# A change to a kernel

A Trainium2 kernel in raw Bass. Each change is traced through the code before it is run; then its result is given, and at the end why.

## The inputs

From the reference program:

~~~python
kernel_name = 'mk_early_fusion_embed_d2_tok_img768_r4_f2d255'
~~~

The reference program's inputs, by name, type and shape:

~~~text
x: float32 [4, 3, 512, 192]
x_txt: int32 [4, 128]
L0_tok_freq_bands: float32 [6]
L0_tok_W: float32 [192, 6912]
L0_txt_emb: float32 [8000, 192]
L0_txt_norm_w: float32 [2, 192]
L0_txt_in_proj_w: float32 [2, 192, 768]
L0_txt_conv_w: float32 [2, 384, 1, 4]
L0_txt_conv_b: float32 [2, 384]
L0_txt_x_proj_w: float32 [2, 384, 44]
L0_txt_dt_proj_w: float32 [2, 12, 384]
L0_txt_dt_proj_b: float32 [2, 384]
L0_txt_A_log: float32 [2, 384, 16]
L0_txt_D: float32 [2, 384]
L0_txt_out_proj_w: float32 [2, 384, 192]
L0_attn_w_qkv: float32 [576, 192]
L0_attn_b_qkv: float32 [576]
L0_attn_w_proj: float32 [192, 192]
L0_attn_b_proj: float32 [192]
L0_attn_projection: float32 [64, 16]
L0_ffn_Wqkv: float32 [192, 576]
L0_ffn_Wproj: float32 [192, 192]
L0_ffn_Wrouter: float32 [192, 8]
L0_ffn_W1: float32 [8, 192, 768]
L0_ffn_W2: float32 [8, 768, 192]
L0_ffn_ln1_g: float32 [192]
L0_ffn_ln1_b: float32 [192]
L0_ffn_ln2_g: float32 [192]
L0_ffn_ln2_b: float32 [192]
L1_attn_w_qkv: float32 [192, 576]
L1_attn_w_proj: float32 [192, 192]
L1_attn_b_proj: float32 [192]
L1_attn_fir_short_w: float32 [12, 16, 3]
L1_attn_fir_long_w: float32 [12, 16, 7]
L1_attn_mix: float32 [12, 12]
L1_attn_w_prune: float32 [192, 60]
L1_attn_b_prune: float32 [60]
L1_attn_w_g1: float32 [192, 192]
L1_attn_b_g1: float32 [192]
L1_attn_w_g2: float32 [192, 12]
L1_attn_b_g2: float32 [12]
L1_attn_w_id: float32 [192, 192]
L1_attn_id_static_logit: float32 [12]
L1_attn_w_idgate: float32 [192, 12]
L1_attn_b_idgate: float32 [12]
L1_ffn_gate_w: float32 [192, 8]
L1_ffn_gate_b: float32 [8]
L1_ffn_w1: float32 [8, 192, 768]
L1_ffn_b1: float32 [8, 768]
L1_ffn_w2: float32 [8, 768, 192]
L1_ffn_b2: float32 [8, 192]
~~~

## The kernel

This version passes the check below. Parts that the changes do not touch are left out, as marked.

~~~python
import math
from contextlib import ExitStack
import concourse.bass as bass
from concourse import mybir
F32 = mybir.dt.float32
I32 = mybir.dt.int32
BF16 = mybir.dt.bfloat16
ALU = mybir.AluOpType
ACT = mybir.ActivationFunctionType
AX = mybir.AxisListType
B = 4
NI = 512
# ... lines 13 to 19 left out
H = 12
# ... lines 21 to 25 left out
class InOrder:
    def __init__(self, eng, own, per_turn=0):
        self.eng, self.own, self.per_turn, self.base, self.n = eng, own, per_turn, 0, 0
    def turn(self, i, before=0):
        self.base, self.n = i * self.per_turn + before, 0
    def step(self, ins):
        ins.then_inc(self.own, 1)
        self.n += 1
        self.eng.wait_ge(self.own, self.base + self.n)
    def announce(self, ins, sem, value):
        ins.then_inc(sem, 1)
        self.eng.wait_ge(sem, value)
# ... lines 38 to 40 left out
    def sem_step(self):
        self.eng.sem_inc(self.own, 1)
        self.n += 1
    def wait(self):
        self.eng.wait_ge(self.own, self.base + self.n)
    def ended(self):
        assert self.n == self.per_turn, (self.n, self.per_turn)
class Ring:
    def __init__(self, eng, banks, filled, taken, per_turn):
        self.eng, self.banks, self.filled, self.taken, self.per_turn = eng, banks, filled, taken, per_turn
        self.base, self.n = 0, 0
    def turn(self, i, before=0):
        assert before or self.n in (0, self.per_turn), (self.n, self.per_turn)
        self.base, self.n = i * self.per_turn + before, 0
    def restart(self, i, before=0):
        self.turn(i, before)
        self.eng.wait_ge(self.taken, self.base + len(self.banks))
    def bank(self):
        return self.banks[self.n % len(self.banks)]
    def free(self):
        self.eng.wait_ge(self.taken, self.base + self.n + 1)
# ... lines 62 to 65 left out
    def arrived(self, n=None):
        self.eng.wait_ge(self.taken, self.base + len(self.banks) + (self.n if n is None else n))
    def get(self):
        self.eng.wait_ge(self.filled, self.base + self.n + 1)
# ... lines 70 to 73 left out
    def done(self):
        self.eng.wait_ge(self.taken, self.base + len(self.banks) + self.n)
    def ended(self):
        assert self.n == self.per_turn, (self.n, self.per_turn)
class Memory:
# ... lines 79 to 87 left out
    def sbuf(self, name, shape, dt=F32):
        return self.stack.enter_context(self.nc.sbuf_tensor(f"{self.stage}_{name}", shape, dt))
# ... lines 90 to 94 left out
    def sems(self, *names):
        return [self.sem(n) for n in names]
# ... lines 97 to 105 left out
def image_embedding(nc, h, io):
    with Memory(nc, "img") as m:
# ... lines 108 to 117 left out
        (w_in, x_in0, x_in1, x_free, turns_ready, turns_free, rest_ready, folded_ready, rest_free,
         feat_ready, feat_free, out_ready, out_free, dve_own, pool_own) = m.sems(
# ... lines 120 to 122 left out
        w_parts = m.sems("w_part0", "w_part1", "w_part2")
        KPART = KTILES // len(w_parts)
        with nc.Block() as block:
            @block.sync
            def _(sp):
                sp.dma_start(freq[:, :], io["freq"]).then_inc(w_in, 16)
                sp.dma_start(shift[:, :], io["sincos_shift"]).then_inc(w_in, 16)
                with sp.Fori(0, B // 2) as bb:
                    for half in range(2):
                        for c in range(JC):
                            n = half * JC + c
                            sp.wait_ge(x_free, bb * (2 * JC) + n + 1)
                            sp.dma_start(x[:, n % 2, :], io["x"][bass.ds(bb * (2 * JC) + n, 1)].rearrange("o p n -> p (o n)")).then_inc(x_in[n % 2], 16)
# ... lines 136 to 181 left out
            def _(act):
                act.sem_inc(rest_free, 2)
                for part, arrived in enumerate(w_parts):
                    act.dma_start(w[:, part * KPART:(part + 1) * KPART, :], io["tok_w"][:, part * KPART:(part + 1) * KPART, :]).then_inc(arrived, 16)
# ... lines 186 to 229 left out
FT = DI // P
# ... lines 231 to 237 left out
TXT = B * NT
NO_PAST = 200.0
def text_embedding(nc, h, ident, io):
    with Memory(nc, "txt") as m:
# ... lines 242 to 244 left out
        rows = m.sbuf("rows", [P, B], I32)
# ... lines 246 to 277 left out
        state = m.sbuf("state", [P, 2, FT, TXT])
        read = m.sbuf("read", [P, 2, FT, TXT])
        c_row = m.sbuf("c_row", [P, 2, TXT])
        bank = m.psum("bank", [P, 8, 512])
        XNT, XR, RES, XDB, DT, BN, CN, Y, OUT = 0, 2, 5, 0, 5, (0, 1), (5, 6), 2, 0
        (ids_in, fixed_in, weights_in, weights_free, rows_ready, x_in, padding, xn_ready, xnT_psum, xnT_ready, xz_psum,
         xz_taken, conv_ready, u_ready, xd_psum, xd_ready, dt_psum, e_ready, rate_ready, delta_ready, exponent_ready,
         decay_ready, scanned, c_ready, bc_psum, stack_ready, pick_ready, read_ready, read_free, y_ready, out_psum, x_ready,
         dve_own, act_own, square_ready, root_ready, a_log_ready, z_ready, w_ready, ln_ready) = m.sems(*(
# ... lines 287 to 292 left out
        with nc.Block() as block:
# ... lines 294 to 308 left out
            def _(pool):
# ... lines 310 to 314 left out
                for b in range(B):
                    nc.gpsimd.indirect_dma_start(out=h[:, b * TB + TB - 1, :], out_offset=None, in_=io["emb"],
                                                 in_offset=bass.IndirectOffsetOnAxis(ap=rows[:, b:b + 1], axis=0)).then_inc(x_in, 16)
# ... lines 318 to 326 left out
            def _(dve):
# ... lines 328 to 333 left out
                nc.vector.tensor_copy(rows[:, :], idf[:, :]).then_inc(rows_ready, 1)
# ... lines 335 to 337 left out
                with dve.Fori(0, LAYERS) as l:
# ... lines 339 to 387 left out
                    dve.wait_ge(u_ready, l * FT + FT)
# ... lines 389 to 421 left out
            def _(act):
# ... lines 423 to 428 left out
                with act.Fori(0, LAYERS) as l:
# ... lines 430 to 439 left out
                    for f in range(FT):
                        act.wait_ge(conv_ready, l * FT + f + 1)
                        nc.scalar.activation(u[:, f, :], conv[:, f, :], ACT.Silu, bias=par[:, f, CONV_B:CONV_B + 1]).then_inc(u_ready, 1)
# ... lines 443 to 458 left out
            def _(pe):
# ... lines 460 to 462 left out
                with pe.Fori(0, LAYERS) as l:
# ... lines 464 to 474 left out
                    for f in range(FT):
                        pe.wait_ge(u_ready, l * FT + f + 1)
# ... lines 477 to 523 left out
def norm_rows(nc, dve, own, z, src, b, dst=None):
    dst = dst or (lambda s: z.xn[:, s, :])
# ... lines 526 to 535 left out
    for s in range(TB):
        nc.vector.tensor_scalar(dst(s), src(s), z.mv[:, s, 0:1], z.rstd[:, s:s + 1], ALU.subtract, ALU.mult).then_inc(z.xn_ready, 1)
# ... lines 538 to 548 left out
def copy_transposed(nc, bank, xT, ready, scale=None, shift=None):
    for k in range(2):
        for src, dst in ((bank[0:CH, k, :], xT[0:CH, k, 0:4 * P]), (bank[0:CH, 2, k * P:(k + 1) * P], xT[0:CH, k, 4 * P:])):
# ... lines 552 to 556 left out
def fill(nc, pool, sem, pairs):
# ... lines 558 to 561 left out
def load(sp, pairs, sem):
    for dst, src in pairs:
# ... lines 564 to 567 left out
GH = H // 2
PAIRS = H // 2
DV = D + 1
PAIR = 2 * DV
# ... lines 572 to 574 left out
def performer(nc, h, ident, io):
    with Memory(nc, "perf") as m:
# ... lines 577 to 589 left out
        bank = m.psum("bank", [P, 8, 512])
        banks = (3, 4, 5, 6, 7)
        (loaded, set_up, filled, taken, attn_ready, aT_psum, aT_ready, h_ready, dve_own) = m.sems(
            *"loaded set_up filled taken attn_ready aT_psum aT_ready h_ready dve_own".split())
        pairs = ((w, io["perf_w"]), (wp, io["perf_wp"]), (feat, io["perf_feat"]))
# ... lines 595 to 597 left out
        with nc.Block() as block:
# ... lines 599 to 605 left out
            def _(dve):
# ... lines 607 to 612 left out
                with dve.Fori(0, B) as b:
# ... lines 614 to 633 left out
                    for part in range(2):
                        src = ring.get()
                        got = of_three(src)
# ... lines 637 to 640 left out
                    for s in range(TB):
                        for part in range(2):
                            src = ring.get()
                            got = of_three(src)[:, :, 0:PAIR].rearrange("p j (g c) -> p j g c", g=2)
# ... lines 645 to 737 left out
def attention_operands(nc, h, x1, v, qk_rows, ident, io):
    with Memory(nc, "qk") as m:
# ... lines 740 to 746 left out
        bank = m.psum("bank", [P, 8, 512])
        banks = (3, 4, 5, 6, 7)
        (loaded, set_up, filled, taken, stored, dve_own) = m.sems(*"loaded set_up filled taken stored dve_own".split())
        pairs = ((wqk, io["att_wqk"]), (wv, io["att_wv"]), (ln, io["att_ln"]))
# ... lines 751 to 844 left out
    at, n = {("rows", 0): ROW_UNITS}, ROW_UNITS
# ... lines 846 to 858 left out
    at, n = {}, 0
# ... lines 860 to 871 left out
def softmax_attention(nc, x1, v, qk_rows, ident, io):
    exp_at, top_at = exp_counts(), top_counts()
    with Memory(nc, "att") as m:
# ... lines 875 to 887 left out
        bank = m.psum("bank", [P, 8, 512])
        exp_banks, top_banks, OUT = (0, 1, 2), (3, 4, 5), 6
        (loaded, set_up, top_filled, top_taken, exp_filled, exp_taken, times_v_done, sums_ready, sums_used, placed_ready, attn_ready,
         ones_ready, dve_own) = m.sems(
            *("loaded set_up top_filled top_taken exp_filled exp_taken times_v_done sums_ready sums_used placed_ready attn_ready "
              "ones_ready dve_own").split())
        lot_in = m.sems(*(f"lot_in{i}" for i in range(LOTS)))
# ... lines 895 to 901 left out
        with nc.Block() as block:
            @block.sync
            def _(sp):
                load(sp, ((wp, io["att_wp"]),), loaded)
                for g in range(LOTS_ALL):
# ... lines 907 to 909 left out
                    for i, buf in enumerate((q, k)):
                        for at, pair in enumerate(STACK):
                            src = qk_rows[(b * 2 + i) * PARTS + pair[i], lot * LOT * D:(lot + 1) * LOT * D, :]
                            sp.dma_start(buf[at * D:(at + 1) * D, heads_of(g), :], src.rearrange("(h d) n -> d h n", d=D)).then_inc(lot_in[lot], 16)
# ... lines 914 to 917 left out
            def _(dve):
# ... lines 919 to 930 left out
                def place(g):
                    ring.done()
                    own.step(nc.vector.tensor_reduce(negmax[:, :], peak[:, :, :, :].rearrange("p j s c -> p (j s) c"), AX.X, ALU.max, negate=True))
                    if g >= 2:
                        dve.wait_ge(exp_filled, exp_at["rows", g - 2])
                    cols = [placed[:, g % 2, :, p] for p in range(PARTS)]
                    split_bf16(nc, own, negmax[:, :], cols, rest[:, :]).then_inc(placed_ready, 1)
                def normalize(g):
# ... lines 939 to 941 left out
                    for s0, s1 in ((0, 4), (4, TB)):
                        got = by_token(ring.get(), s1 - s0)
# ... lines 944 to 967 left out
            def _(act):
# ... lines 969 to 978 left out
                def rows(g):
# ... lines 980 to 1116 left out
def route_tokens(nc, name, k, src, share, table, x_rows, weights, weights_in, ident, ln, io):
    slots = slots_for(k)
    with Memory(nc, f"{name}_route") as m:
# ... lines 1120 to 1123 left out
        before = m.sbuf("before", [P, E, E])
# ... lines 1125 to 1146 left out
        bank = m.psum("bank", [P, 8, 512])
        LOGITS, EARLIER, TOTAL = 3, 0, 1
        (loaded, set_up, blank_in, home_ready, logits_psum, gap_ready, exp_ready, chosen_ready, counted, where_ready,
         kept, copied, pool_own, scattered, dve_own, router_step) = m.sems(*(
             "loaded set_up blank_in home_ready logits_psum gap_ready exp_ready chosen_ready counted where_ready kept copied pool_own scattered "
             "dve_own router_step").split())
        pairs = ((wr, io[f"{name}_wr"]), (before, io["before"]), (earlier, io["earlier"]), (slot_no, io["slot_no"][:, 0:slots]), (home, io["home"]))
# ... lines 1154 to 1158 left out
        with nc.Block() as block:
# ... lines 1160 to 1166 left out
            def _(pool):
                fill(nc, pool, set_up, ((ones[:, :], 1.0), (z.xT[CH:CH + 1, :, :], 1.0)))
                pool.sem_inc(kept, 1)
                with pool.Fori(0, B) as b:
                    pool.wait_ge(z.xn_ready, b * TB + TB)
                    pool.sem_inc(pool_own, 1)
                    nc.gpsimd.tensor_copy(xn[:, bass.ds(b * TB, TB), 0:C], z.xn[:, :, :]).then_inc(copied, 1)
# ... lines 1174 to 1186 left out
            def _(dve):
# ... lines 1188 to 1214 left out
                if k == 2:
# ... lines 1216 to 1219 left out
                    nc.vector.tensor_tensor(share[:, 1, :], best[:, 1, :], best[:, 0, :], ALU.subtract).then_inc(gap_ready, 1)
# ... lines 1221 to 1263 left out
            def _(pe):
# ... lines 1265 to 1277 left out
                mask = either[:, :, :].rearrange("p t e -> p (t e)")
                nc.tensor.matmul(bank[:, EARLIER, 0:TILES * E], earlier[:, :], mask, start=True, stop=True)
                nc.tensor.matmul(bank[:, TOTAL, 0:TILES * E], ones[:, :], mask, start=True, stop=True).then_inc(counted, 1)
def always(d):
    return True
def run_slots(nc, name, k, table, x_rows, y_rows, w1, w2, b2, weights_in, ident, ln):
    slots = slots_for(k)
    rows = CH if k == 2 else CH + 1
    with Memory(nc, f"{name}_slots") as m:
# ... lines 1287 to 1293 left out
        bank = m.psum("bank", [P, 8, 512])
        UP, OUT, XT = (0, 2), 6, 7
        (ones_ready, staged, dest_ready, pool_own, wide_ready, xT_psum, xT_ready, up_psum, hT_ready, y_psum, y_ready) = m.sems(
            *"ones_ready staged dest_ready pool_own wide_ready xT_psum xT_ready up_psum hT_ready y_psum y_ready".split())
        x_in = m.sems("x_in0", "x_in1")
        y_stored = m.sems("y_stored0", "y_stored1")
# ... lines 1300 to 1317 left out
        with nc.Block() as block:
# ... lines 1319 to 1378 left out
            def _(act):
# ... lines 1380 to 1388 left out
                def turn(i, c, p, exists):
                    if exists(0):
                        for part, (f0, f1) in enumerate(PARTS_OF_FF):
                            act.wait_ge(up_psum, i * 2 + part + 1)
                            nc.scalar.activation(hT[:, c, f0:f1, :], bank[:, UP[c] + part, 0:(f1 - f0) * P].rearrange("p (f t) -> p f t", t=P),
# ... lines 1394 to 1399 left out
            def _(pe):
# ... lines 1401 to 1405 left out
                def widen(i, c):
                    pe.wait_ge(wide_ready, i + 1)
                    pe.wait_ge(xT_ready, i * 2 + 2)
                    for part, (f0, f1) in enumerate(PARTS_OF_FF):
                        for f in range(f0, f1):
                            for half in range(2):
                                n = rows if half else CH
                                ins = nc.tensor.matmul(bank[:, UP[c] + part, (f - f0) * P:(f - f0 + 1) * P], wide[0:n, c, half, f * P:(f + 1) * P],
                                                       xT[0:n, c, half, :], start=(half == 0), stop=(half == 1))
                        ins.then_inc(up_psum, 1)
                def narrow(c, e):
                    for f in range(FFT):
                        ins = nc.tensor.matmul(bank[:, OUT, 0:C], hT[:, c, f, :], w2[:, bass.ds(e, 1), f, :].rearrange("p o c -> p (o c)"),
# ... lines 1419 to 1436 left out
def combine(nc, name, k, h, x1, share, y_rows):
    with Memory(nc, f"{name}_combine") as m:
        found = m.sbuf("found", [P, B, k, TB, C])
        base_ready, scaled, added = m.sems("base_ready", "scaled", "added")
        found_in = m.sems(*(f"found_in{b}" for b in range(B)))
        with nc.Block() as block:
# ... lines 1443 to 1449 left out
            def _(dve):
                done = InOrder(dve, added)
                for b in range(B):
                    rows = h[:, b * TB:(b + 1) * TB, :]
                    if k == 1:
                        dve.wait_ge(found_in[b], 16)
                        done.step(nc.vector.tensor_tensor(rows, rows, found[:, b, 0, :, :], ALU.add))
# ... lines 1457 to 1465 left out
                    done.step(nc.vector.tensor_tensor(rows, rows, found[:, b, 0, :, :], ALU.add))
            @block.gpsimd
            def _(pool):
                if k == 2:
                    for b in range(B):
                        rows = h[:, b * TB:(b + 1) * TB, :]
                        nc.gpsimd.tensor_tensor(rows, rows, x1[:, b * TB:(b + 1) * TB, :], ALU.add).then_inc(base_ready, 1)
# ... lines 1473 to 1480 left out
def experts(nc, h, x1, ident, io, top2):
# ... lines 1482 to 1485 left out
    with Memory(nc, name) as m:
# ... lines 1487 to 1492 left out
        weights_in, ln_in = m.sems("weights_in", "ln_in")
# ... lines 1494 to 1500 left out
                    sp.dma_start(ln[:, :, :], io["moe_ln"]).then_inc(ln_in, 16)
                    sp.wait_ge(ln_in, 16)
        route_tokens(nc, name, k, x1 if top2 else h, share, table, x_rows, weights, weights_in, ident, ln, io)
        run_slots(nc, name, k, table, x_rows, y_rows, w1, w2, b2, (weights_in, 16 * len(weights)), ident, ln)
        combine(nc, name, k, h, x1, share, y_rows)
# ... lines 1506 to 1512 stand in the diff
PATHS = 5
SIDE = C + H + H * PATHS
SHORT, LONG = 3, 7
PAD = LONG - 1
MIX_ITEMS = 4 + TB + TB + 4 + TB + TB + 1
def mix_paths(nc, h, part, delta_weight, kq, k_rows, v_rows, ident, io):
    with Memory(nc, "mix") as m:
# ... lines 1520 to 1547 left out
        bank = m.psum("bank", [P, 8, 512])
        act_banks, banks = (0, 1, 2), (3, 4, 5, 6, 7)
        (loaded, set_up, mixer_ready, static_ready, filled, taken, act_filled, act_taken, norm2_ready, norm_ready, unit_ready,
         side_ready, dyn_ready, gap_ready, exp_ready, fir_ready, gate_raw, gate_ready, rows_stored, part_ready,
         dve_own) = m.sems(*(
             "loaded set_up mixer_ready static_ready filled taken act_filled act_taken norm2_ready norm_ready unit_ready "
             "side_ready dyn_ready gap_ready exp_ready fir_ready gate_raw gate_ready rows_stored part_ready dve_own").split())
        pairs = ((wq, io["mix_wq"]), (wkv, io["mix_wkv"]), (wside, io["mix_wside"]), (wg1, io["mix_wg1"]),
                 (bg1, io["mix_bg1"]), (wg2, io["mix_wg2"]), (static, io["mix_static"]), (taps, io["mix_taps"]),
                 (mixer, io["mix_mixer"]), (same_dim, io["same_dim"]), (same, io["same"]))
        LOADED = 16 * len(pairs)
        def heads(ap):
            return ap.rearrange("p s (h d) -> p s h d", h=H)
        def per_head(ap):
            return ap.unsqueeze(3).to_broadcast([P, TB, H, D])
        def weight(p):
            return weights[:, :, :, p]
        with nc.Block() as block:
            @block.sync
            def _(sp):
                load(sp, pairs, loaded)
                with sp.Fori(0, B) as b:
                    sp.wait_ge(unit_ready, b + 1)
                    sp.wait_ge(taken, b * MIX_ITEMS + len(banks) + 4 + TB)
                    for dram, buf in ((k_rows, unit[:, :, :]), (v_rows, kv[:, :, C:])):
                        sp.dma_start(dram[bass.ds(b * N, N), :].rearrange("(s p) c -> p s c", p=P), buf).then_inc(rows_stored, 16)
# ... lines 1574 to 1579 left out
            def _(dve):
# ... lines 1581 to 1591 left out
                with dve.Fori(0, B) as b:
                    own.turn(b, NORM_STEPS)
                    ring.turn(b)
                    for half in range(2):
                        for c in range(2):
                            slot = ring.get()
                            dst = kq[:, half, b, c * NC // 2:(c + 1) * NC // 2, CK:]
# ... lines 1599 to 1618 left out
                    nc.vector.tensor_tensor(weights[:, :, :, :], logits, top[:, :, :].unsqueeze(3).to_broadcast([P, TB, H, PATHS]),
                                            ALU.subtract).then_inc(gap_ready, 1)
# ... lines 1621 to 1649 left out
                    own.step(nc.vector.tensor_tensor(weights[:, :, :, :], weights[:, :, :, :],
                                                     total[:, :, :].unsqueeze(3).to_broadcast([P, TB, H, PATHS]), ALU.mult))
                    own.count(nc.vector.tensor_copy(delta_weight[:, bass.ds(b * TB, TB), :], weight(2)))
                    dve.wait_ge(dyn_ready, b + 1)
                    own.step(nc.vector.tensor_tensor(dyn[:, :, :], dyn[:, :, :], static[:, :].unsqueeze(1).to_broadcast([P, TB, H]), ALU.mult))
# ... lines 1655 to 1666 left out
                    own.step(nc.vector.tensor_tensor(part[:, bass.ds(b * TB, TB), :], sum_[:, :, :], term[:, :, :], ALU.add))
# ... lines 1668 to 1670 left out
            def _(act):
# ... lines 1672 to 1678 left out
                with act.Fori(0, B) as b:
# ... lines 1680 to 1697 left out
            def _(pe):
# ... lines 1699 to 1703 left out
                def columns(ring, w, at, rows, half_tokens):
                    slot = ring.free()
                    for k in range(2):
                        ins = nc.tensor.matmul(bank[0:rows, slot, 0:HALF], w[:, k, at:at + rows],
                                               z.xT[0:CH, k, half_tokens * HALF:(half_tokens + 1) * HALF], start=(k == 0), stop=(k == 1))
                    ring.fill(ins)
                pe.wait_ge(z.xn_ready, TB)
                transpose_rows(nc, pe, lambda s, k: z.xn[:, s, k * CH:(k + 1) * CH], ident, bank, z.psum_ready)
                with pe.Fori(0, B) as b:
# ... lines 1713 to 1715 left out
                    for half in range(2):
                        for c in range(2):
                            columns(ring, wq, half * CH, CH, c)
# ... lines 1719 to 1729 left out
                    for half in range(2):
                        for c in range(2):
                            columns(up, wg1, half * CH, CH, c)
                    for half in range(2):
                        for c in range(2):
                            columns(ring, wkv, C + half * CH, CH, c)
# ... lines 1736 to 1755 left out
                                ins = nc.tensor.matmul(bank[:, slot, which * C:(which + 1) * C], fir[:, which, k, s * P:(s + 1) * P],
                                                       mixer[:, k, :], start=(k == 0), stop=(k == 1))
                        ring.fill(ins)
                    ring.ended()
                    up.ended()
MIX_DVE_STEPS = 46
# ... lines 1762 to 1768 stand in the diff
        bank = m.psum("bank", [CB, 4, 512])
# ... lines 1770 to 1780 stand in the diff
                own.step(compute.memset(tt[:, :, e0:e1, :], 0.0))
                for i in range(CK):
                    own.step(compute.memset(tt[:, i, e0:e1, i], 1.0))
                eng.wait_ge(a_in, 16 * GH)
                for j in range(CK - 1):
                    shape = [GH * GROUPS, j + 1, e1 - e0, CK - 1 - j]
                    below = product[:, 0:j + 1, e0:e1, j + 1:]
                    own.step(compute.tensor_tensor(below, a[:, j + 1:, e0:e1, j].rearrange("p k e -> p e k").unsqueeze(1).to_broadcast(shape),
                                                   tt[:, 0:j + 1, e0:e1, j].unsqueeze(3).to_broadcast(shape), ALU.mult))
                    last = compute.tensor_tensor(tt[:, 0:j + 1, e0:e1, j + 1:], tt[:, 0:j + 1, e0:e1, j + 1:], below, ALU.subtract)
                    if j < CK - 2:
                        own.step(last)
                    else:
# ... lines 1794 to 1812 stand in the diff
                k_blocks(nc.gpsimd, 0, 0).then_inc(even_ready, 1)
                with pool.Fori(1, NC // 2) as cc:
                    pool.wait_ge(filled, cc * 2 - 1)
                    k_blocks(nc.gpsimd, cc * 2, 0).then_inc(even_ready, 1)
# ... lines 1817 to 1837 stand in the diff
                    return dram.rearrange("h i s j -> (h i) (s j)")
                def by_system(buf, dram, g):
                    return buf[g * GROUPS:(g + 1) * GROUPS].rearrange("p i e j -> p i (e j)"), dram[g].rearrange("i (p e) j -> p i (e j)", p=GROUPS)
                sp.wait_ge(taken, NC * 2)
                flat = grams[:, :, :, :].rearrange("p n c j -> p (n c j)")
                sp.dma_start(by_row(g_dram), flat).then_inc(stored, 16)
                sp.wait_ge(stored, 16)
                for g in range(GH):
# ... lines 1846 to 1848 left out
                for g in range(GH):
                    src, dst = by_system(tt, tt_dram, g)
                    sp.dma_start(dst, src).then_inc(stored, 16)
                sp.wait_ge(stored, 16 * GH + 16)
# ... lines 1853 to 1855 left out
            def _(act):
                for dram, buf in ((k_rows, keys), (v_rows, values)):
                    for half in range(2):
                        for g in range(GH):
                            act.dma_start(buf[g * CK:(g + 1) * CK, half * B:(half + 1) * B, :, :].rearrange("p b c e -> p (b c) e"),
                                          chunk_rows(dram, half, g)).then_inc(rows_in, 16)
                act.wait_ge(rows_in, 16 * 2 * H)
def chunk_rows(dram, half, g):
    at = half * CH + g * D
# ... lines 1865 to 1887 stand in the diff
            @block.sync
            def _(sp):
                sp.wait_ge(o_taken, 2 * NC + 2)
                for half in range(2):
                    for g in range(GH):
                        sp.dma_start(chunk_rows(o_rows, half, g),
                                     values[g * CK:(g + 1) * CK, part(half), :, :].rearrange("p b c e -> p (b c) e")).then_inc(o_stored, 16)
# ... lines 1895 to 1902 stand in the diff
                for c in range(2):
                    make_blocks(c, c)
                with pool.Fori(1, NC // 2) as cc:
                    for c in range(2):
                        pool.wait_ge(s_psum, cc * 4 + c * 2 - 2)
                        make_blocks(cc * 2 + c, c)
# ... lines 1909 to 1924 stand in the diff
                    for z in range(2):
# ... lines 1926 to 1932 stand in the diff
                    make_block(i, 0, 0)
                with dve.Fori(0, NC // 2 - 1) as cc:
                    for c in range(2):
                        chunk(cc * 2 + c, c, True)
                chunk(NC - 2, 0, True)
                chunk(NC - 1, 1, False)
            @block.scalar
            def _(act):
                act.sem_inc(o_taken, 2)
                with act.Fori(0, NC // 2) as cc:
                    for c in range(2):
                        step = cc * 2 + c
                        for z in range(2):
                            at = step * 2 + z + 1
                            act.wait_ge(o_psum, at)
# ... lines 1948 to 1959 stand in the diff
                        step = cc * 2 + c
# ... lines 1961 to 1982 stand in the diff
        context = m.sbuf("context", [P, TB, C])
        cT = m.sbuf("cT", [CH + 1, 2, N])
        wp = m.sbuf("wp", [CH + 1, 2, C])
        bank = m.psum("bank", [P, 8, 512])
        banks = (3, 4, 5, 6, 7)
        (loaded, set_up, scaled, context_ready, cT_psum, cT_ready, filled, taken) = m.sems(
            *"loaded set_up scaled context_ready cT_psum cT_ready filled taken".split())
        pairs = ((wp, io["proj_w"]),)
        LOADED = 16 * (len(pairs) + B)
        with nc.Block() as block:
            @block.sync
            def _(sp):
                load(sp, pairs, loaded)
# ... lines 1996 to 2002 left out
            def _(dve):
# ... lines 2004 to 2006 left out
                def contexts(here, n):
                    nc.vector.tensor_tensor(context[:, :, :].rearrange("p s (h d) -> p (s h) d", h=H),
                                            delta[:, here, :].rearrange("p s (h d) -> p (s h) d", h=H),
                                            delta_weight[:, here, :].rearrange("p s h -> p (s h)").unsqueeze(2).to_broadcast([P, TB * H, D]),
                                            ALU.mult).then_inc(scaled, 1)
                    dve.wait_ge(scaled, n + 1)
                    nc.vector.tensor_tensor(context[:, :, :], context[:, :, :], part[:, here, :], ALU.add).then_inc(context_ready, 1)
                contexts(slice(0, TB), 0)
                with dve.Fori(0, B) as b:
                    ring.turn(b)
                    for s in range(TB):
# ... lines 2018 to 2020 left out
                        if s == 0:
                            contexts(bass.ds(following(b) * TB, TB), b + 1)
                    ring.ended()
            @block.scalar
            def _(act):
                with act.Fori(0, B + 1) as b:
# ... lines 2027 to 2029 left out
            def _(pe):
# ... lines 2031 to 2035 left out
                with pe.Fori(0, B) as b:
# ... lines 2037 to 2044 left out
                    pe.wait_ge(context_ready, b + 2)
                    transpose_rows(nc, pe, lambda s, k: context[:, s, k * CH:(k + 1) * CH], ident, bank, cT_psum)
                    ring.ended()
def delta_attention(nc, h, part, ident, io):
    scratch = {k: nc.dram_tensor(k, (B * N, C), F32, kind="Internal").ap() for k in ("k_rows", "v_rows", "o_rows")}
    systems = {k: nc.dram_tensor(k, (GH, CK, STREAMS * NC, CK), F32, kind="Internal").ap() for k in ("g_rows", "t_rows")}
# ... lines 2051 to 2057 stand in the diff
            @block.sync
            def _(sp):
                sp.wait_ge(masks_in, load(sp, ((mask, io["head_mask"]), (upto, io["upto"])), masks_in))
        mix_paths(nc, h, part, delta_weight, kq, scratch["k_rows"], scratch["v_rows"], ident, io)
        by_stream = kq[:, :, :, :, :].rearrange("p z b c t -> p (z b) c t")
        with Memory(nc, "chunks") as n:
            grams = n.sbuf("grams", [CB, STREAMS, NC, CK])
            reads = n.sbuf("reads", [CB, STREAMS, NC, CK])
            keys = n.sbuf("keys", [CB, STREAMS, NC, CK])
            values = n.sbuf("values", [CB, STREAMS, NC, CK])
            chunk_products(nc, by_stream, grams, reads, keys, values, scratch["k_rows"], scratch["v_rows"], mask, upto,
                           systems["g_rows"], systems["t_rows"])
            delta_rule(nc, by_stream, grams, reads, keys, values, scratch["o_rows"], mask)
        project_paths(nc, h, part, delta_weight, scratch["o_rows"], ident, io)
def store(nc, h, out):
    with Memory(nc, "store") as m:
        stored = m.sem("stored")
        with nc.Block() as block:
            @block.sync
            def _(sp):
                rows = out.rearrange("b (s p) c -> p (b s) c", p=P)
                for b in range(B):
                    sp.dma_start(rows[:, b * TB:(b + 1) * TB, :], h[:, b * TB:(b + 1) * TB, :]).then_inc(stored, 16)
                sp.wait_ge(stored, 16 * B)
def program(nc, io, out):
    with Memory(nc, "all") as m:
# ... lines 2084 to 2095 left out
        with Memory(nc, "values") as n:
# ... lines 2097 to 2104 left out
def layouts(i, np):
    a = {}
    flat = i["x"].reshape(B, NI, 3 * C).transpose(0, 2, 1)
    a["x"] = np.concatenate([flat[:, :512].reshape(B, 4, P, NI),
                             np.concatenate([flat[:, 512:], flat[:, 512:]], 1)[:, None]], 1).reshape(B * JC, P, NI)
    wt = i["L0_tok_W"].T.reshape(3 * C, 2 * BANDS, C)
    main = wt[:512].reshape(4, P, 2 * BANDS, C).transpose(1, 0, 2, 3).reshape(P, 8 * BANDS, C)
    last = np.concatenate([wt[512:, :BANDS], wt[512:, BANDS:]], 0)
    a["tok_w"] = np.concatenate([main, last], 1)
    a["freq"] = np.broadcast_to(i["L0_tok_freq_bands"], (P, BANDS))
    a["sincos_shift"] = np.stack([np.where(np.arange(P) < 64, 0.0, math.pi / 2), np.full(P, math.pi / 2)], 1).astype(np.float32)
    a["ident"] = np.eye(P, dtype=np.float32)
# ... lines 2117 to 2120 left out
    def biased(w, bias, columns=0):
        out = np.zeros((CH + 1, 2, max(columns, w.shape[-1])), w.dtype)
# ... lines 2123 to 2130 left out
    a["txt_par"] = tiles(np.concatenate([i["L0_txt_conv_w"][:, :, 0], i["L0_txt_conv_b"][..., None], i["L0_txt_dt_proj_b"][..., None],
                                         i["L0_txt_A_log"], i["L0_txt_D"][..., None]], -1))
    w = i["L0_txt_x_proj_w"]
    a["x_proj"] = tiles(np.concatenate([w[..., RANK:]] * 3 + [w[..., :RANK]], -1))
    a["dt_proj"] = i["L0_txt_dt_proj_w"]
    a["out_proj"] = tiles(i["L0_txt_out_proj_w"])
    pick = np.zeros((3, BC, BC, P), np.float32)
    pick[:, np.arange(BC), np.arange(BC)] = 1
# ... lines 2139 to 2142 left out
    def blocks(w):
        out = np.zeros((GH, D, GH, w.shape[0]), w.dtype)
        for g in range(GH):
            out[g, :, g] = w.T
        return out.reshape(CH, GH * w.shape[0])
    a["perf_w"] = biased(i["L0_attn_w_qkv"].T, i["L0_attn_b_qkv"])
    a["perf_wp"] = biased(i["L0_attn_w_proj"].T, i["L0_attn_b_proj"])
    a["perf_feat"] = blocks(i["L0_attn_projection"])
# ... lines 2151 to 2154 left out
    a["att_ln"] = np.stack([vector(i["L0_ffn_ln1_g"]), vector(i["L0_ffn_ln1_b"])], 1)
    a["home"] = np.arange(B * N, dtype=np.float32).reshape(TILES, P).T
    for name, k in (("moe", 2), ("ffn", 1)):
        rows = slots_for(k) * P
        a[f"{name}_blank"] = np.zeros((rows, C + 1), np.float32)
        a[f"{name}_blank"][:, C] = k * B * N + np.arange(rows)
    a["earlier"] = np.triu(np.ones((P, P), np.float32), 1)
    a["slot_no"] = np.arange(slots_for(2), dtype=np.float32)[None]
    a["before"] = np.broadcast_to(np.tril(np.ones((E, E), np.float32), -1), (P, E, E))
    a["moe_ln"] = np.stack([vector(i["L0_ffn_ln2_g"]), vector(i["L0_ffn_ln2_b"])], 1)
# ... lines 2165 to 2170 left out
    a["ffn_b1"] = np.stack([np.zeros_like(b1), b1], 1)[None]
    a["ffn_w2"] = i["L1_ffn_w2"].reshape(E, FFT, P, C).swapaxes(1, 2)
    a["ffn_b2"] = np.broadcast_to(i["L1_ffn_b2"], (P, E, C))
# ... lines 2174 to 2176 left out
    a["mix_wside"] = biased(np.concatenate([i["L1_attn_w_id"], i["L1_attn_w_idgate"], i["L1_attn_w_prune"]], 1),
                            np.concatenate([np.zeros(C, np.float32), i["L1_attn_b_idgate"], i["L1_attn_b_prune"]]))
    a["mix_wg1"] = halves(i["L1_attn_w_g1"])
    a["mix_bg1"] = vector(i["L1_attn_b_g1"])
    a["mix_wg2"] = biased(i["L1_attn_w_g2"], i["L1_attn_b_g2"], NARROW)
    a["mix_static"] = np.broadcast_to(i["L1_attn_id_static_logit"], (P, H))
    a["mix_taps"] = halves(np.concatenate([i["L1_attn_fir_short_w"].reshape(C, SHORT), i["L1_attn_fir_long_w"].reshape(C, LONG)], 1))
# ... lines 2184 to 2190 stand in the diff
def kernel(**inputs):
    import numpy as np
    import concourse.bacc as bacc
    from concourse.bass_utils import run_bass_kernel_spmd
    arrays = layouts({k: np.asarray(v) for k, v in inputs.items()}, np)
    nc = bacc.Bacc("TRN2", target_bir_lowering=False, num_devices=1)
    io = {k: nc.dram_tensor(f"in_{k}", v.shape, mybir.dt.from_np(v.dtype), kind="ExternalInput").ap()
# ... lines 2198 to 2202 left out
~~~

## The check

Each version is built for the chip and then run in the instruction-level simulator with its race detector on. The run must end, and the outputs must be finite and agree with the reference within bounds. A version can fail by a data race, a semaphore race, a deadlock, NaN or inf, wrong values, a read of memory that it has not written, or a refusal by the build. The simulator fills memory that was never written with NaN and refuses most reads of bytes that still belong to an earlier tile. The race detector takes semaphore waits and drains, with what follows from them, as order. Queue order serves between TensorE's matmuls and transposes, except in the row-tile case below; on another engine it does not order a compute instruction's write after an earlier compute instruction's read, whatever the distance. It also counts as data races, when nothing orders them, two engines on one PSUM bank and 32-partition quadrant, reads included; two matmuls from different row tiles of one tiling mode into one bank and quadrant; and two Pool instructions in which different Q7 cores both read or both write the same 16 partitions, the cores being counted from each operand's start partition. A wait on an engine's compute instruction covers its earlier compute instructions. Most reads of SBUF or PSUM bytes last written under another tensor's name are refused, padding included.

## Change 1, to the kernel above

~~~diff
--- before.py
+++ after.py
@@ -1506,7 +1506,8 @@
 CK = 16
 NC = N // CK
 CB = GH * CK
-WIDTH = 6
+WAYS = 2
+DIAG = CB // (WAYS * CK)
 DVE_EACH = 11
 EACH = 16
 STREAMS = 2 * B
@@ -1762,7 +1763,7 @@
 def chunk_products(nc, kq, grams, reads, keys, values, k_rows, v_rows, mask, upto, g_dram, tt_dram):
     GROUPS = STREAMS * NC // EACH
     with Memory(nc, "gram") as m:
-        k_block = m.sbuf("k_block", [CB, 2, STREAMS, GH, CK])
+        k_block = m.sbuf("k_block", [CB, 2, STREAMS, WAYS, CK])
         a = m.sbuf("a", [GH * GROUPS, CK, EACH, CK])
         tt = m.sbuf("tt", [GH * GROUPS, CK, EACH, CK])
         product = m.sbuf("product", [GH * GROUPS, CK, EACH, CK])
@@ -1770,11 +1771,11 @@
         (rows_in, even_ready, odd_ready, filled, taken, stored, a_in, zeroed, solved, back, dve_own, pool_own) = m.sems(
             *"rows_in even_ready odd_ready filled taken stored a_in zeroed solved back dve_own pool_own".split())
         with nc.Block() as block:
-            def of_step(step, at):
-                return bank[:, step * 2:step * 2 + 2, 0:B * 6 * CK].rearrange("p z (n c) -> p z n c", n=B)[:, :, :, at * 2 * CK:(at + 1) * 2 * CK]
+            def of_step(step):
+                return bank[:, step * 2:step * 2 + 2, 0:B * 2 * CK].rearrange("p z (n c) -> p z n c", n=B)
             def k_blocks(eng, step, c):
-                return eng.tensor_tensor(k_block[:, c, :, :, :], kq[:, :, step, 0:CK].unsqueeze(2).to_broadcast([CB, STREAMS, GH, CK]),
-                                         mask[:, :].unsqueeze(2).unsqueeze(1).to_broadcast([CB, STREAMS, GH, CK]), ALU.mult)
+                return eng.tensor_tensor(k_block[:, c, :, :, :], kq[:, :, step, 0:CK].unsqueeze(2).to_broadcast([CB, STREAMS, WAYS, CK]),
+                                         mask[:, :].unsqueeze(2).unsqueeze(1).to_broadcast([CB, STREAMS, WAYS, CK]), ALU.mult)
             def halves(ap):
                 return ap.rearrange("p (z n) c -> p z n c", z=2)
             def solve(compute, own, eng, e0, e1):
@@ -1794,19 +1795,19 @@
                         last.then_inc(solved, 1)
             @block.vector
             def _(dve):
-                def copy_out(step, c, at):
+                def copy_out(step, c):
                     dve.wait_ge(filled, step + 1)
-                    got = of_step(c, at)
+                    got = of_step(c)
                     nc.vector.tensor_copy(halves(grams[:, :, step, :]), got[:, :, :, 0:CK]).then_inc(taken, 1)
                     nc.vector.tensor_tensor(halves(reads[:, :, step, :]), got[:, :, :, CK:],
                                             upto[:, :].unsqueeze(1).unsqueeze(1).to_broadcast([CB, 2, B, CK]), ALU.mult).then_inc(taken, 1)
                 k_blocks(nc.vector, 1, 1).then_inc(odd_ready, 1)
-                copy_out(0, 0, 0)
-                copy_out(1, 1, 1)
+                copy_out(0, 0)
+                copy_out(1, 1)
                 with dve.Fori(1, NC // 2) as cc:
                     k_blocks(nc.vector, cc * 2 + 1, 1).then_inc(odd_ready, 1)
                     for c in range(2):
-                        copy_out(cc * 2 + c, c, 2)
+                        copy_out(cc * 2 + c, c)
                 solve(nc.vector, InOrder(dve, dve_own), dve, 0, DVE_EACH)
             @block.gpsimd
             def _(pool):
@@ -1817,21 +1818,22 @@
                 solve(nc.gpsimd, InOrder(pool, pool_own), pool, DVE_EACH, EACH)
             @block.tensor
             def _(pe):
-                def products(step, c, first):
+                def products(step, c):
                     for n in range(STREAMS):
-                        ins = nc.tensor.matmul(bank[:, c * 2 + n // B, (n % B) * 6 * CK:(n % B + 1) * 6 * CK],
-                                               k_block[:, c, n, :, :].rearrange("p h t -> p (h t)"),
-                                               kq[:, n, bass.ds(first, 3), :].rearrange("p c t -> p (c t)"), start=True, stop=True)
+                        for r in range(DIAG):
+                            rows = slice(r * WAYS * CK, (r + 1) * WAYS * CK)
+                            ins = nc.tensor.matmul(bank[rows, c * 2 + n // B, (n % B) * 2 * CK:(n % B + 1) * 2 * CK],
+                                                   k_block[rows, c, n, :, :].rearrange("p h t -> p (h t)"), kq[rows, n, step, :], start=True, stop=True)
                     ins.then_inc(filled, 1)
                 pe.wait_ge(even_ready, 1)
-                products(0, 0, 0)
+                products(0, 0)
                 pe.wait_ge(odd_ready, 1)
-                products(1, 1, 0)
+                products(1, 1)
                 with pe.Fori(1, NC // 2) as cc:
                     for c, ready in ((0, even_ready), (1, odd_ready)):
                         pe.wait_ge(ready, cc + 1)
                         pe.wait_ge(taken, cc * 4 + c * 2 - 2)
-                        products(cc * 2 + c, c, cc * 2 + c - 2)
+                        products(cc * 2 + c, c)
             @block.sync
             def _(sp):
                 def by_row(dram):
@@ -1865,23 +1867,23 @@
     return dram.rearrange("(n t) c -> t n c", t=CK)[:, :, at:at + D]
 def delta_rule(nc, kq, tt, reads, keys, values, o_rows, mask):
     with Memory(nc, "delta") as m:
-        state = m.sbuf("state", [CB, 2, WIDTH, CK])
-        resid = m.sbuf("resid", [CB, 2, WIDTH, CK])
-        update = m.sbuf("update", [CB, 2, WIDTH, CK])
+        state = m.sbuf("state", [CB, 2, B, CK])
+        resid = m.sbuf("resid", [CB, 2, B, CK])
+        update = m.sbuf("update", [CB, 2, B, CK])
         K_T, T_T, Q_T, R_T, K = range(5)
-        blocks = [m.sbuf(f"block{i}", [CB, 2, STREAMS, GH, CK]) for i in range(5)]
+        blocks = [m.sbuf(f"block{i}", [CB, 2, STREAMS, WAYS, CK]) for i in range(5)]
         bank = m.psum("bank", [CB, 8, 512])
-        (blocks_dve, blocks_pool, zeroed, ks_psum, resid_ready, u_psum, u_ready, s_psum, s_ready, o_psum, o_taken,
-         o_stored) = m.sems(*("blocks_dve blocks_pool zeroed ks_psum resid_ready u_psum u_ready s_psum s_ready "
+        (blocks_dve, blocks_pool, ks_psum, resid_ready, u_psum, u_ready, s_psum, s_ready, o_psum, o_taken,
+         o_stored) = m.sems(*("blocks_dve blocks_pool ks_psum resid_ready u_psum u_ready s_psum s_ready "
                               "o_psum o_taken o_stored").split())
         KS, U, SB, O = 0, 2, 4, 6
         def part(z):
             return slice(z * B, (z + 1) * B)
         def own_columns(slot):
-            return bank[:, slot, 0:B * (WIDTH + 1) * CK].rearrange("p (b e) -> p b e", b=B)[:, :, 0:CK]
+            return bank[:, slot, 0:B * CK].rearrange("p (b e) -> p b e", b=B)
         def spread(ap):
-            return ap.unsqueeze(2).to_broadcast([CB, STREAMS, GH, CK])
-        masks = mask[:, :].unsqueeze(2).unsqueeze(1).to_broadcast([CB, STREAMS, GH, CK])
+            return ap.unsqueeze(2).to_broadcast([CB, STREAMS, WAYS, CK])
+        masks = mask[:, :].unsqueeze(2).unsqueeze(1).to_broadcast([CB, STREAMS, WAYS, CK])
         def operands(i, c):
             return {K_T: kq[:, :, c, 0:CK], T_T: tt[:, :, c, :], Q_T: kq[:, :, c, CK:], R_T: reads[:, :, c, :], K: keys[:, :, c, :]}[i]
         with nc.Block() as block:
@@ -1895,8 +1897,6 @@
                 sp.wait_ge(o_stored, 16 * H)
             @block.gpsimd
             def _(pool):
-                for buf in (resid, update):
-                    nc.gpsimd.memset(buf[:, :, :, :], 0.0).then_inc(zeroed, 1)
                 def make_blocks(step, c):
                     for i in (R_T, K):
                         nc.gpsimd.tensor_tensor(blocks[i][:, c], spread(operands(i, step)), masks, ALU.mult).then_inc(blocks_pool, 1)
@@ -1909,16 +1909,15 @@
             @block.vector
             def _(dve):
                 nc.vector.memset(state[:, :, :, :], 0.0).then_inc(s_ready, 2)
-                dve.wait_ge(zeroed, 2)
                 def make_block(i, step, c):
                     nc.vector.tensor_tensor(blocks[i][:, c], spread(operands(i, step)), masks, ALU.mult).then_inc(blocks_dve, 1)
                 def chunk(step, c, more):
                     for z in range(2):
                         dve.wait_ge(ks_psum, step * 2 + z + 1)
-                        nc.vector.tensor_tensor(resid[:, z, 0:B, :], values[:, part(z), step, :], own_columns(KS + z), ALU.subtract).then_inc(resid_ready, 1)
+                        nc.vector.tensor_tensor(resid[:, z, :, :], values[:, part(z), step, :], own_columns(KS + z), ALU.subtract).then_inc(resid_ready, 1)
                     for z in range(2):
                         dve.wait_ge(u_psum, step * 2 + z + 1)
-                        nc.vector.tensor_copy(update[:, z, 0:B, :], own_columns(U + z)).then_inc(u_ready, 1)
+                        nc.vector.tensor_copy(update[:, z, :, :], own_columns(U + z)).then_inc(u_ready, 1)
                     if more:
                         make_block(K_T, step + 1, 1 - c)
                         make_block(T_T, step + 1, 1 - c)
@@ -1926,7 +1925,7 @@
                         at = step * 2 + z + 1
                         dve.wait_ge(s_psum, at)
                         dve.wait_ge(s_ready, at)
-                        nc.vector.tensor_tensor(state[:, z, 0:B, :], state[:, z, 0:B, :], own_columns(SB + z), ALU.add).then_inc(s_ready, 1)
+                        nc.vector.tensor_tensor(state[:, z, :, :], state[:, z, :, :], own_columns(SB + z), ALU.add).then_inc(s_ready, 1)
                         if z == 0 and more:
                             make_block(Q_T, step + 1, 1 - c)
                 for i in (K_T, T_T, Q_T):
@@ -1948,12 +1947,16 @@
                             nc.scalar.activation(values[:, part(z), step, :], own_columns(O + z), ACT.Copy).then_inc(o_taken, 1)
             @block.tensor
             def _(pe):
-                def columns(buf, z):
-                    return buf[:, z, :, :].rearrange("p w e -> p (w e)")
-                def product(z, dst, i, c, rhs, start, stop):
+                def pairs(n, dst, z):
+                    for r in range(DIAG):
+                        rows = slice(r * WAYS * CK, (r + 1) * WAYS * CK)
+                        yield rows, bank[rows, dst + z, n * CK:(n + 1) * CK]
+                def stationary(i, rows, c, at):
+                    return blocks[i][rows, c, at].rearrange("p h t -> p (h t)")
+                def product(z, dst, i, c, rhs):
                     for n in range(B):
-                        ins = nc.tensor.matmul(bank[:, dst + z, n * WIDTH * CK:(n + 1) * WIDTH * CK],
-                                               blocks[i][:, c, z * B + n].rearrange("p h t -> p (h t)"), columns(rhs, z), start=start, stop=stop)
+                        for rows, out in pairs(n, dst, z):
+                            ins = nc.tensor.matmul(out, stationary(i, rows, c, z * B + n), rhs[rows, z, n, :], start=True, stop=True)
                     return ins
                 with pe.Fori(0, NC // 2) as cc:
                     for c in range(2):
@@ -1961,22 +1964,21 @@
                         pe.wait_ge(blocks_dve, step * 3 + 3)
                         for z in range(2):
                             pe.wait_ge(s_ready, step * 2 + z + 1)
-                            product(z, KS, K_T, c, state, True, True).then_inc(ks_psum, 1)
+                            product(z, KS, K_T, c, state).then_inc(ks_psum, 1)
                         for z in range(2):
                             pe.wait_ge(resid_ready, step * 2 + z + 1)
-                            product(z, U, T_T, c, resid, True, True).then_inc(u_psum, 1)
+                            product(z, U, T_T, c, resid).then_inc(u_psum, 1)
                         pe.wait_ge(blocks_pool, step * 2 + 2)
                         for z in range(2):
                             at = step * 2 + z + 1
                             pe.wait_ge(u_ready, at)
                             pe.wait_ge(o_taken, at)
                             for n in range(B):
-                                out = bank[:, O + z, n * WIDTH * CK:(n + 1) * WIDTH * CK]
-                                at_n = z * B + n
-                                nc.tensor.matmul(out, blocks[Q_T][:, c, at_n].rearrange("p h t -> p (h t)"), columns(state, z), start=True, stop=False)
-                                ins = nc.tensor.matmul(out, blocks[R_T][:, c, at_n].rearrange("p h t -> p (h t)"), columns(update, z), start=False, stop=True)
+                                for rows, out in pairs(n, O, z):
+                                    nc.tensor.matmul(out, stationary(Q_T, rows, c, z * B + n), state[rows, z, n, :], start=True, stop=False)
+                                    ins = nc.tensor.matmul(out, stationary(R_T, rows, c, z * B + n), update[rows, z, n, :], start=False, stop=True)
                             ins.then_inc(o_psum, 1)
-                            product(z, SB, K, c, update, True, True).then_inc(s_psum, 1)
+                            product(z, SB, K, c, update).then_inc(s_psum, 1)
 def project_paths(nc, h, part, delta_weight, o_rows, ident, io):
     with Memory(nc, "proj") as m:
         delta = m.sbuf("delta", [P, TILES, C])
@@ -2051,7 +2053,7 @@
     with Memory(nc, "l1") as m:
         delta_weight = m.sbuf("delta_weight", [P, TILES, H])
         kq = m.sbuf("kq", [CH, 2, B, NC, 2 * CK])
-        mask = m.sbuf("mask", [CB, GH])
+        mask = m.sbuf("mask", [CB, WAYS])
         upto = m.sbuf("upto", [CB, CK])
         masks_in = m.sem("masks_in")
         with nc.Block() as block:
@@ -2184,7 +2186,7 @@
     a["mix_mixer"] = halves(np.repeat(np.repeat(i["L1_attn_mix"], D, 0), D, 1))
     a["same_dim"] = halves(np.tile(np.eye(D, dtype=np.float32), (H, H)))
     a["same"] = halves(np.eye(C, dtype=np.float32))
-    a["head_mask"] = np.repeat(np.eye(GH, dtype=np.float32), CK, 0)
+    a["head_mask"] = np.tile(np.repeat(np.eye(WAYS, dtype=np.float32), CK, 0), (DIAG, 1))
     a["upto"] = np.tile(np.triu(np.ones((CK, CK), np.float32)), (GH, 1))
     a["proj_w"] = biased(i["L1_attn_w_proj"], i["L1_attn_b_proj"])
     return {k: np.ascontiguousarray(v) for k, v in a.items()}
~~~

### Trace

1. The hunks in order.
   - Constants: `WIDTH` goes; `WAYS = 2` and `DIAG = CB // (WAYS * CK)` come.
   - `chunk_products`: `k_block` narrows from `GH` to `WAYS` blocks. `of_step` reads columns 0:128 of two banks and loses `at`, and so does `copy_out`.
   - PE `products`: three matmuls per stream on 32-partition slices, with `kq[rows, n, step, :]` as moving operand.
   - `delta_rule`: `state`, `resid` and `update` become `[CB, 2, B, CK]`, and `blocks` narrow to `WAYS`. Semaphore `zeroed`, the two Pool memsets and their wait go. `own_columns` is packed.
   - PE `product` and the O pair: split over `pairs`, in banks KS 0-1, U 2-3, SB 4-5, O 6-7.
   - `mask` becomes `[CB, WAYS]`; `head_mask` becomes a tiled eye(2).

2. Sizes. `GH = H // 2` is 6, `CK` 16, so `CB` is 96 and `DIAG` is 96 // 32 = 3. The slices are 0:32, 32:64 and 64:96. `kq` is allocated with `CH` partitions and was already broadcast to `[CB, ...]`, so its 96 partitions cover every slice. All changed SBUF buffers shrink.

3. Mask. `np.repeat(np.eye(2), 16, 0)` has 32 rows; tiled three times it is [96, 2]. Row p has its one in column (p // 16) % 2. In slice r, rows of head 2r keep block 0 and rows of head 2r+1 keep block 1. Output partition 32r + 16w + t is head 2r+w, row t, which equals the old h*16+t. The cross-pair terms were zeros in the old block diagonal, so dropping them loses nothing.

4. Are the new matmul operands legal? In `chunk_products` the stationary slice is [32, 2, 16] flattened to [32, 32], the moving one is [32, 32], and the output is `bank[rows, ..., 32 columns]`, 32 partitions. In `delta_rule` the output is [32, 16]. Row tiles start at 0, 32 and 64 and the outputs at the same partitions; the Trainium skill's TensorE page names 0/32/64/96 as the legal starts for row and column tiles. The shapes and starts fit. No operand steps across partitions in a later dim.

5. Which chunk does the moving operand name? For steps 0 and 1, `kq[rows, n, 0, :]` and `[.., 1, :]`. For cc=1, c=0, the old window started at 0 and `at=2` picked chunk 2; the new index is step 2 directly. At cc = NC/2-1, c=1, it is NC-1, the last valid chunk. Column 0:16 of each 32 gives the gram and 16:32 gives the read product, as `copy_out` takes them. `of_step(c)` covers banks 2c and 2c+1, columns 0:128, n at 32n; the PE writes bank `c * 2 + n // B` at `(n % B) * 32`. Every read column is written, all 96 partitions included, by r = 0, 1, 2.

6. Do row tiles in one bank collide? Slice r always writes quadrant r: partitions 0-31, 32-63, 64-95. Two matmuls from different row tiles into one bank and quadrant would count, but row tile 0 never writes quadrant 1 or 2, and so on. Successive n in one quadrant come from the same row tile, and queue order serves there. This closes on `bank[rows, dst + z, ...]` with the same `rows` for operands and output.

7. Does the single increment still cover the three row tiles? `ins.then_inc(filled, 1)` sits on n=7, r=2. A wait on an engine's compute instruction covers its earlier compute instructions, and the skill's TensorE page says that concurrent tiled matmuls complete in program order. Thus `filled` = step+1 means that all 24 matmuls have landed. `product` returns the last `ins` in the same manner.

8. Buffer reuse in `chunk_products`. At cc=1, c=0 the PE waits `taken` >= 2, both reads of step 0, before banks 0-1 are rewritten. c=1 waits 4. Pool rewrites `k_block[:, 0]` after `filled` >= 1, the end of step 0. DVE rewrites half 1 after its own `copy_out(1, 1)` waited `filled` >= 2. A middle trip, cc=3, c=1: `taken` >= 12, steps 0 to 5 complete, so banks 2-3 of step 5 are free. Counts of increments per step are unchanged: one `filled`, two `taken`.

9. Accumulation in the O banks. For one n and r the order is Q_T with `start=True`, then R_T with `start=False`, at the same 16 columns. Could the start of r=1 clear the bits of r=0? The skill's PSUM page gives the zero region as the bank times the quadrants written, so r=1 clears quadrant 1 only. The start for n=1, r=0 clears quadrant 0 of the bank after the n=0 pair is complete; data stay. No group is open when its bits are cleared.

10. Packed results. `own_columns(slot)` takes columns 0:64 as [96, 4, 16]; the PE writes n*16:(n+1)*16 for n=0..3. `rhs[rows, z, n, :]` is stream z*B+n, matched by stationary `z * B + n` and `values[:, part(z), step, :]`. The old diagonal stride of 7*16 picked slot n of output n, the same quantity.

11. The removed memsets. Does any byte of `resid` or `update` now go unwritten? The padding columns 4 and 5 are gone with the shape; `resid[:, z, :, :]` writes all four streams before `resid_ready`, and `update` likewise before `u_ready`. The PE waits for both. `state` is memset over its whole shape with `s_ready` += 2.

12. What else did `dve.wait_ge(zeroed, 2)` order? Only the Pool memsets of `resid` and `update`, which went with it. `zeroed` leaves both the tuple and the string: 11 names each side. The `zeroed` of the gram stage remains in its own list. Pool now begins with `make_blocks`, which needs nothing from the memsets.

13. Hand run of `delta_rule`, step 0: `s_ready` is 2, so both KS products run; `ks_psum` 1, 2; DVE writes `resid`; U products; `update`; the PE waits `blocks_pool` >= 2, `u_ready` and `o_taken` (seeded 2), fills O and then SB, `s_psum` 1. DVE adds into state 0, making `s_ready` 3. That write follows `s_psum`, which covers the Q_T reads of `state` in all three row tiles. Step 1 KS z=0 waits 3, z=1 waits 4. U banks are rewritten after the next `resid_ready`, whose instruction follows the old `update` copy; SB banks after the next `u_ready`, which follows the state adds. At the last step `more` is False and no block is made.

14. Block reuse. K_T and T_T of half 1-c are rewritten after `u_psum` of the current step, later than their readers of the step before. Q_T waits `s_psum`. Pool at cc=1, c=0 waits `s_psum` >= 2, both halves of step 0. The narrower width alters none of these counts.

15. Weighing. No fault follows from the steps. The riskiest new access is the group of concurrent 32-row matmuls into one PSUM bank; it closes on `rows` selecting row tile and output quadrant together, with the last `ins` signalling. What stays open is a builder restriction on tiled fp32 matmuls that no printed line shows. The forecast is a pass.

Verdict before the run: it passes the check (chance of passing: 88 in 100).

### Result

The version was refused by the build.

~~~text
AssertionError: matmul with a register-addressed operand needs every operand at partition 0; lhsT starts at partition 32
  line 2070, in delta_attention: chunk_products(nc, by_stream, grams, reads, keys, values, scratch["k_rows"], scratch["v_rows"], mask, upto,
  line 1819, in chunk_products: @block.tensor
  line 1836, in _: products(cc * 2 + c, c)
  line 1825, in products: ins = nc.tensor.matmul(bank[rows, c * 2 + n // B, (n % B) * 2 * CK:(n % B + 1) * 2 * CK],
~~~

## Trying a fix

The build refuses a matmul that has a register-addressed operand while `lhsT` starts at partition 32. The refused call is `products(cc * 2 + c, c)`, where `cc` comes from `pe.Fori`, so `kq[rows, n, step, :]` carries a register. In `k_block[rows, c, n, :, :]` and the output, `c`, `n` and `r` are Python numbers. At r=0 all operands start at partition 0; r=1 gives `rows` 32:64, the 32 of the message. `products(0, 0)` and `products(1, 1)` passed with static steps. Change 1's row slices around the register index set it off. A repair has to make that index static: unrolling this one loop does so without a staging buffer or new counts. In `delta_rule` the PE loop puts `step` only into waits; its matmul operands use Python `c`, `z`, `n` and `rows`.

~~~diff
--- before.py
+++ after.py
@@ -1830,5 +1830,5 @@
                 pe.wait_ge(odd_ready, 1)
                 products(1, 1)
-                with pe.Fori(1, NC // 2) as cc:
+                for cc in range(1, NC // 2):
                     for c, ready in ((0, even_ready), (1, odd_ready)):
                         pe.wait_ge(ready, cc + 1)
~~~

Every `step` on the PE is now a Python number, so no matmul of `products` has a register operand and the slices at 32 and 64 are addressed statically. The waits on `ready` and `taken` keep their values, and the other engines keep their loops. The new risk is a longer PE program, 24 matmuls for each unrolled step. A second refusal in `delta_rule` could still show, though its operands are static. A pass is likely. Chance of passing: 86 in 100.

The patched version passed the check.

The run confirms that the patched version builds and passes; it was not run on a chip. The patch cures the fault for the check and keeps the row tiles, giving up the rolled PE loop of `chunk_products` for a longer program. The forecast's "Every `step` on the PE is now a Python number" holds for `products` alone: in `delta_rule` the PE's `step` still comes from `pe.Fori` and enters its waits. "A repair has to make that index static" holds only while the row slices stay: a register index in the moving operand, as here, is accepted where every operand starts at partition 0.

## Why change 1 failed

The rule comes from the message: the builder accepts a matmul operand addressed through a register only if all of that matmul's operands start at partition 0.

Before the change the loop also had such a moving operand, through `bass.ds(first, 3)`. It met the rule because `k_block[:, c, n, :, :]`, `kq[:, n, ...]` and `bank[:, ...]` all started at partition 0.

On a chip. The build refuses this version, so no program exists and nothing reaches a chip.

The trace in hindsight. Step 4 went wrong. It asked "Are the new matmul operands legal?", took shapes and start partitions, and answered "The shapes and starts fit." It did not ask how each address is formed. The skill's 0/32/64/96 starts were taken as sufficient for a matmul whose address comes from a register.

Step 5 came closest. It evaluated `kq[rows, n, step, :]` at cc=1 and at the last trip with plain integers, so the `Fori` register disappeared from view. Step 15 then left open a restriction on "tiled fp32 matmuls", close to the place but without the register that decides the case.

The printed code shows both ingredients together: `products(cc * 2 + c, c)` under `pe.Fori`, and `rows` starting at 32 and 64. Knowledge of the builder's rule was needed to join them. The patch changed only the header of the PE loop in `chunk_products`; `delta_rule` and its PE loop passed as change 1 wrote them.

To carry over. When any operand of a matmul starts above partition 0, as in row tiles, check for each call whether any of its operands is addressed through a register, such as a `Fori` index, since the builder refuses that combination. A call with a constant index does not vouch for the same helper called with a register.
